# A change to a kernel

A Trainium2 kernel in raw Bass. Each change is traced through the code before it is run; then its result is given, and at the end why.

## The inputs

From the reference program:

~~~python
kernel_name = 'mk_conv_seq_d2_conv_nhwc64_r4_99efa2'
~~~

The reference program's inputs, by name, type and shape:

~~~text
x: float32 [4, 64, 64, 16]
L0_conv_g1: float32 [16]
L0_conv_b1: float32 [16]
L0_conv_g2: float32 [16]
L0_conv_b2: float32 [16]
L0_conv_w_te: float32 [16, 32]
L0_conv_b_te: float32 [32]
L0_conv_w_fc: float32 [64, 64]
L0_conv_b_fc: float32 [64]
L0_conv_w_tp: float32 [32, 16]
L0_conv_b_tp: float32 [16]
L0_conv_w_fe: float32 [16, 32]
L0_conv_b_fe: float32 [32]
L0_conv_w_dw: float32 [3, 3, 1, 32]
L0_conv_b_dw: float32 [32]
L0_conv_w_fp: float32 [32, 16]
L0_conv_b_fp: float32 [16]
L1_conv_w_hidden: float32 [16, 192]
L1_conv_w_qkv: float32 [3, 3, 192, 192]
L1_conv_w_out: float32 [64, 16]
L1_conv_ln1_scale: float32 [16]
L1_conv_ln1_bias: float32 [16]
L1_conv_ln2_scale: float32 [64]
L1_conv_ln2_bias: float32 [64]
~~~

## The kernel

This version passes the check below. Parts that the changes do not touch are left out, as marked.

~~~python
from contextlib import ExitStack
import numpy as np
import concourse.bass as bass
from concourse import mybir
F32, BF16 = mybir.dt.float32, mybir.dt.bfloat16
ACT = mybir.ActivationFunctionType
ALU = mybir.AluOpType
AX = mybir.AxisListType
P = 128
NB, S, C = 4, 64, 16
G2 = NB // 2
H0 = 32
U = S // 2 + 1
S2 = S + 2
HID = 192
CH = HID // 3
SL, NC = 32, 30
TAPS = 9
SLOTS = 8 + 2
PAD_STORES, PART_STORES, CHUNK_LOADS, FIRST_LOADS = 3, 2, 3 + 4, 3 + 1
FULL = P // C
LANES = ((2, 9, 1, 1), (9, 10, 0, 2))
GROUPS = ((0, 3 * C), (3 * C, 3 * C), (6 * C, 2 * C))
UV = U * S
EPS0, EPS1 = 1e-3, 1e-6
NX = 4
NW = S // NX
WJ = NX + 2
KW = WJ * C + WJ
WARM = 7
FPN = 96
def columns(*sizes):
    at, place = 0, {}
    for name, n in sizes:
        place[name] = (at, at + n)
        at += n
    return place, at
FIRST, NFIRST = columns(("f1a", 4 * U), ("f1b", 4 * U), ("mask", 2), ("sign", 1))
MORE, NMORE = columns(("dre", S), ("selre", S), ("selim", S), ("nselim", S), ("ev", 2 * S), ("e2", P), ("ident", P),
                      ("fq", P), ("fk", P), ("inv4", CH))
TAPC, NTAPC = columns(("rep", KW), ("onessel", KW), ("one1", KW))
MIX_BANKS = (7, 3, 4, 0, 1, 5, 6, 7, 3, 4, 0, 1, 5, 7, 3, 4, 0, 1, 5, 7)
F1_GROUPS = [(g, slice(c, min(c + n, C))) for g in range(G2) for c, n in ((0, 3), (3, 3), (6, 3), (9, 3), (12, 2), (14, 2))]
F1_VECTOR, F1_SCALAR = (4, 5, 6, 8, 10), (0, 1, 2, 3, 7, 9, 11)
SPLIT = [(d, w) for w in range(3) for d in range(3) if (d, w) != (2, 2)]
VECS = "b_te b1 g1 b_fc g2 b2 b_dw ln1_scale ln1_bias ln2_scale ln2_bias".split()
WTS, NWTS = columns(("teT", NB * C), ("te", H0), ("fc", 4 * H0), ("fc2", 4 * H0), ("vecs", len(VECS)), ("tp", 2 * C), ("fe", H0),
                    ("bfe", H0), ("dw", 3 * NX * H0), ("wfp", FPN), ("wo", 2 * C), ("b_tp", C), ("b_fp", C), ("hid", 2 * H0))
def constants():
    first, more, taps = np.zeros((P, NFIRST)), np.zeros((P, NMORE)), np.zeros((C, NTAPC))
    def put(name, a):
        for place, k in ((FIRST, first), (MORE, more), (TAPC, taps)):
            if name in place:
                lo, hi = place[name]
                k[:a.shape[0], lo:hi] = a.reshape(a.shape[0], hi - lo)
# ... lines 56 to 88 left out
    pr, pc = np.meshgrid(np.arange(8), np.arange(8), indexing="ij")
    ang = lambda f: 2 * np.pi * (f[0] * pr + f[1] * pc).ravel() / 8
    fr, fi, ir, ii = (np.zeros((32, 64)) for _ in range(4))
    for s, f in enumerate(slots):
        fr[s], fi[s] = np.cos(ang(f)), -np.sin(ang(f))
        ir[s], ii[s] = 2 * np.cos(ang(f)) / 64, -2 * np.sin(ang(f)) / 64
    for s, (f, h) in enumerate(((real[0], real[1]), (real[2], real[3])), start=len(slots)):
        fr[s], fi[s] = np.cos(ang(f)), np.cos(ang(h))
        ir[s], ii[s] = np.cos(ang(f)) / 64, np.cos(ang(h)) / 64
    by_pixel = lambda m: m.reshape(32, 8, 8).transpose(0, 2, 1).reshape(32, 64)
    fr, fi, ir, ii = map(by_pixel, (fr, fi, ir, ii))
    put("fq", np.tile(np.concatenate([fr, fi, fr, fi]).T, (2, 1)))
    put("fk", np.tile(np.concatenate([fr, fi, fi, fr]).T, (2, 1)))
    pair = (np.arange(32) >= len(slots))[:, None]
    put("inv4", np.concatenate([ir, np.where(pair, ii, -ir), np.where(pair, 0, ii), np.where(pair, 0, ii)]))
    put("rep", np.concatenate([np.tile(np.eye(C), (1, WJ)), np.zeros((C, WJ))], 1))
    put("onessel", np.concatenate([np.zeros((C, WJ * C)), np.ones((C, WJ))], 1))
    put("one1", np.concatenate([np.zeros((1, WJ * C)), np.ones((1, WJ))], 1))
    ones = np.zeros((WJ, NW, NB, S2))
    for j in range(WJ):
        for t in range(NW):
            if 0 <= NX * t - 1 + j < S:
                ones[j, t, :, 1:S + 1] = 1
    return [a.astype(np.float32) for a in (first, more, taps, ones.reshape(WJ, -1))]
def laid_out(i):
    w = np.zeros((P, NWTS), np.float32)
    def put(name, a, row=0, at=0):
        lo = WTS[name][0] + at
        w[row:row + a.shape[0], lo:lo + a.shape[1]] = a
# ... lines 118 to 124 left out
    for n, v in enumerate(VECS):
        a = i[("L1_conv_" if v.startswith("ln") else "L0_conv_") + v]
        put("vecs", np.tile(a, copies.get(v, 1))[:, None], at=n)
# ... lines 128 to 147 left out
def two_blocks(nc, x, weights, wqkv, first, more, taps, ones_rows, norm2, out):
    with ExitStack() as ctx:
        def sb(name, shape, dtype=F32):
            return ctx.enter_context(nc.sbuf_tensor(name, shape, dtype))
        def sem(name):
            return ctx.enter_context(nc.semaphore(name))
        psum = ctx.enter_context(nc.psum_tensor("psum", [P, 8 * 512], F32))
        bank = [psum[:, 512 * i:512 * i + 512] for i in range(8)]
        padded = nc.dram_tensor("padded", (SLOTS, C, NB, 8 * S2), F32, kind="Internal").ap()
        parts = nc.dram_tensor("parts", (NB, 8, C, 3, 8 * S2), BF16, kind="Internal").ap()
        kf, km, kt, wt = sb("kf", [P, NFIRST]), sb("km", [P, NMORE]), sb("kt", [C, NTAPC]), sb("wt", [P, NWTS])
        def const(name, rows=P):
            for place, k in ((FIRST, kf), (MORE, km), (TAPC, kt), (WTS, wt)):
                if name in place:
                    lo, hi = place[name]
                    return k[0:min(rows, k.shape[0]), lo:hi]
        def vec(name, rows=P):
            n = WTS["vecs"][0] + VECS.index(name)
            return wt[0:rows, n:n + 1]
# ... lines 167 to 176 left out
        UW = S * S2
# ... lines 178 to 208 left out
        stat = sb("stat", [P, 2, 4, 8])
        flat = lambda a: a[:, :, :, :].rearrange("p g x c -> p (g x c)")
        spare = arena[:, UW:2 * UW]
        kh, pr = spare[:, 0:1024], spare[:, 1024:2048]
        yt = spare[:, 2048:4096].rearrange("p (i e n) -> p i e n", i=4, e=2)
        oc = flat(zp)[:, 0:3 * 512].rearrange("p (i n) -> p i n", i=3)
        oq = flat(zp)[:, 3 * 512:4 * 512]
        qkv = [a.rearrange("p (e t n) -> p e t n", e=2, t=4) for a in
               (spec[:, 0:8 * HID], spec[:, 8 * HID:16 * HID], flat(sq)[:, 0:8 * HID], flat(x1)[:, 0:8 * HID])]
# ... lines 218 to 241 left out
        tr_mm, tr_ev = sem("tr_mm"), sem("tr_ev")
# ... lines 243 to 248 left out
        fk_mm, f_mm, k_ev, prod, o_mm = sem("fk_mm"), sem("f_mm"), sem("k_ev"), sem("prod"), sem("o_mm")
        o_summed, o_centred, o_squared, o_var, o_sd, o_norm, gated = map(sem, "o_summed o_centred o_squared o_var o_sd o_norm gated".split())
        yt_mm, yt_ev, pj_mm, pj_ev, turned_out, out_pool, out_add, out_st = map(sem, "yt_mm yt_ev pj_mm pj_ev turned_out out_pool out_add out_st".split())
# ... lines 252 to 255 left out
        def spans(n):
            return slice(512 * n, min(512 * n + 512, UV))
        def planes(g):
            return sq[:, g].rearrange("p x c -> p (x c)").rearrange("p (c x) -> p c x", c=C)
        def f1_bank(j):
            return bank[(0, 1, 2, 3, 4, 5, 0, 1, 2, 3, 4, 0)[j]]
        def f1_evac(copy, j):
            g, cs = F1_GROUPS[j]
            n = cs.stop - cs.start
            src = f1_bank(j)[:, 0:4 * U * n].rearrange("p (c b u) -> p c b u", c=n, b=4)
            return copy(f1[:, :, 2 * g:2 * g + 2, :, cs].rearrange("p u b r c -> p c (b r) u"), src)
        def mix_bank(n, turn):
            return bank[MIX_BANKS[NB * n + turn]]
        def f2_bank(n):
            return bank[(0, 1, 2, 5, 6)[n]]
        def ht_rows(m):
            return range(8 * m, 8 * m + 8) if m < 3 else (range(24, 28), range(28, 31), range(31, U))[m - 3]
        def ht_bank(m):
            return bank[{3: 3, 5: 4}.get(m, 6)]
        def w_evac(copy, j):
            g, t4 = divmod(j, 4)
            src = bank[t4][0:WJ * C, :].rearrange("p (t b y) -> p t b y", t=4, b=2)
            return copy(uw[0:WJ * C, 4 * t4:4 * t4 + 4, 2 * g:2 * g + 2, 1:S + 1], src)
        def xs(h):
            return slice(S // 2 * h, S // 2 * (h + 1))
        def half_no(k, g, h):
            return 2 * (G2 * k + g) + h + 1
        def parts_ready(b):
            return b + 3 + 2 * (b // 2)
        def part_of(i, b2):
            return tr9[:, b2, i, 1:9, 1:S + 1]
        def part_store(b, s0, s1, lane, t0):
            return (parts[b, s0 - 2:s1 - 2].rearrange("s c i n -> (s c) i n"),
                    tr9[C * lane:C * (lane + s1 - s0), b % 2, :, t0:t0 + 8, :].rearrange("p i t y -> p i (t y)"))
        def left_of(g, b2):
            return xc[:, g].rearrange("p x c -> p (x c)").rearrange("p (b t y) -> p b t y", b=2, t=8)[:, b2]
        def tr_bank(g, i):
            return bank[(0, 6)[g] + i]
        def x1_bank(j):
            return bank[4 + j]
        def where(n):
            j, r = divmod(n, 4)
            w, b2 = divmod(j, 2)
            return w // 2, w % 2, b2, r // 2, r % 2
        def chunk_landed(engine, n):
            g, th, b2, _, _ = where(n)
            if n == 0:
                engine.wait_ge(im_first, 16 * FIRST_LOADS)
            elif n == 4:
                engine.wait_ge(im_second, 16 * CHUNK_LOADS)
            elif n in (2, 6):
                engine.wait_ge(im_ld[n // 4][0], 16 * CHUNK_LOADS)
            elif n % 4 == 0:
                engine.wait_ge(im_ld[b2][th], 16 * CHUNK_LOADS * (g + 1))
        def gather_into(copy, dst, src, e, n):
            g, th, b2, p, yh = where(n)
            for h in range(2):
                a = src[:, 1 - b2, :, 4 * th + 2 * p + h, 4 * e * yh:4 * e * yh + 4 * e].rearrange("p x (t y) -> p t x y", t=4)
                o = copy(dst[:, n % 2, 2 * h:2 * h + 2].rearrange("p a (q x y) -> p (a q) x y", q=2, x=8), a)
            return o
        def gather_tap(copy, n):
            for h in range(2):
                a = tap_rows[:, :, h, 32 * n:32 * n + 32].rearrange("p x (t y) -> p t x y", t=4)
                o = copy(tap_tile[:, n, 2 * h:2 * h + 2].rearrange("p a (q x y) -> p (a q) x y", q=2, x=8), a)
            return o
        def unit_cols(u):
            w, p = divmod(u, 2)
            x0 = 32 * (w % 2) + 16 * p
            return w // 2, slice(x0, x0 + 16)
        def unit_after(i):
            return 2 * (i // 4) + i % 4 - 2 if i >= 0 and i % 4 >= 2 else None
        def v_of(i):
            return qkv[i % 4][:, :, :, 2 * CH:3 * CH].rearrange("p e t c -> p (e t) c")
        def groups(a):
            return a.rearrange("p (t c) -> p t c", t=8)
        def o_bank(i):
            return bank[6]
        def o_half(e):
            return bank[2 + e][:, 0:256]
        def conv_base(n):
            return {0: 4, 2: 6}.get(n, 0)
        def half_banks(e):
            return psum[:, 2048 * (1 - e):2048 * (1 - e) + 1024].rearrange("p (q s n) -> p q s n", q=2, s=2)
        def half_of(a, e):
            return a[:, 512 * e:512 * e + 512].rearrange("p (q n) -> p q n", q=2)
        def yt_bank(i):
            return bank[6 if i == 13 else 7]
        def unit_bank(u):
            return bank[7 if u < 5 else (4, 5, 6)[u - 5]]
        def fin_of(u):
            return fin if u < 6 else fin_last[u - 6]
        def quarter(a, e):
            return a[:, 256 * e:256 * e + 256]
        def add_residual(engine, u):
            g, cols = unit_cols(u)
            res = lambda a: a[:, g, cols, :].rearrange("p (h x) c -> p x h c", h=2)
            return engine.tensor_tensor(res(ot), fin_of(u)[:, 1].rearrange("p (x h c) -> p x h c", x=8, h=2), res(x2), ALU.add)
        def gd_of(j):
            g, t4 = divmod(j, 4)
            return gd[:, 4 * t4:4 * t4 + 4, 2 * g:2 * g + 2, :]
        @block.sync
        def _(sp_):
# ... lines 358 to 372 left out
            for d, part in SPLIT:
                rows = slice(3 * C * part + d, 3 * C * (part + 1), 3) if part < 2 else slice(6 * C + C * d, 6 * C + C * d + C)
                sp_.dma_start(wc9[rows, :], w9s[:, part, :]).then_inc(wc_ld, 16)
            sp_.wait_ge(m2_mm, 5)
            sp_.dma_start(uw[WJ * C:KW, :, :, :].rearrange("p t b y -> p (t b y)"), ones_rows).then_inc(ld_ones, 16)
            def store_padded(b):
                g, b2 = divmod(b, 2)
                sp_.wait_ge(tr_ev, 2 * (g + 1))
                for s0, s1, lane, t0 in ((1, 9, 0, 1), (0, 1, 7, 0), (9, 10, 0, 2)):
                    sp_.dma_start(padded[s0:s1, :, b, :].rearrange("s c n -> (s c) n"),
                                  tr[C * lane:C * (lane + s1 - s0), g, b2, t0:t0 + 8, :].rearrange("p t y -> p (t y)")).then_inc(st_dma[b], 16)
            def store_parts(b):
                sp_.wait_ge(part_dve, parts_ready(b))
                for lane in LANES:
                    sp_.dma_start(*part_store(b, *lane)).then_inc(st9_dma[b], 16)
            def load_taps(b, t0, t1, done):
                at, w = S2 * t0, S2 * (t1 - t0) - 2
                sp_.wait_ge(st_dma[b], 16 * PAD_STORES)
                slots = padded.rearrange("s c b n -> (s c) b n")
                for dy, (row, n) in enumerate(GROUPS):
                    dst = ui[row:row + n, 1 - b % 2].rearrange("p x t y -> p x (t y)")[:, :, at:at + w]
                    src = bass.AP(padded.tensor, slots[0:1, b, dy + at:dy + at + w].offset, [[NB * 8 * S2, n], [C * NB * 8 * S2, 8], [1, w]])
                    sp_.dma_start(dst, src).then_inc(done, 16)
            def load_last(b, t0, t1, done):
                at, w = S2 * t0, S2 * (t1 - t0) - 2
                sp_.wait_ge(st9_dma[b], 16 * PART_STORES)
                tiles = ui9[:, 1 - b % 2].rearrange("p x t y -> p x (t y)")[:, :, at:at + w]
                for group in range(2):
                    sp_.dma_start(tiles[3 * C * group:3 * C * (group + 1)],
                                  parts[b].rearrange("s c i n -> (c i) s n")[:, :, 2 + at:2 + at + w]).then_inc(done, 16)
                for d in range(2):
                    sp_.dma_start(tiles[6 * C + C * d:6 * C + C * d + C],
                                  parts[b, :, :, d].rearrange("s c n -> c s n")[:, :, 2 + at:2 + at + w]).then_inc(done, 16)
            def load_tap():
                slots = padded.rearrange("s c b n -> (s c) b n")
                src = bass.AP(padded.tensor, slots[2 * C:2 * C + 1, 0, 2:2 * S2].offset, [[NB * 8 * S2, C], [C * NB * 8 * S2, 8], [1, 2 * S2 - 2]])
                sp_.wait_ge(w_mm, 8)
                sp_.dma_start(tap_rows.rearrange("p x t y -> p x (t y)")[:, :, 0:2 * S2 - 2], src).then_inc(im_first, 16)
            def load_chunk(g, th, b2):
                load_taps(2 * g + b2, 4 * th, 4 * th + 4, im_ld[b2][th])
                load_last(2 * g + b2, 4 * th, 4 * th + 4, im_ld[b2][th])
# ... lines 414 to 454 left out
            def per_channel(name):
                return const(name).rearrange("p (a c) -> p a c", a=1).broadcast_to([P, S // 2, C])
            pool_links = [0]
            def pool_link(ins_):
                ins_.then_inc(pool_chain, 1)
                pool_links[0] += 1
                pool.wait_ge(pool_chain, pool_links[0])
            def split(left, a, part, signal):
                pool_link(pool.tensor_copy(part[0], a))
                pool_link(pool.tensor_tensor(left, a, part[0], ALU.subtract))
                pool_link(pool.tensor_copy(part[1], left))
                pool.tensor_tensor(part[2], left, part[1], ALU.subtract).then_inc(signal, 1)
# ... lines 467 to 478 left out
            def along(i):
                return ln2[:, i:i + 1, :].broadcast_to([P, 8, CH])
            pool.wait_ge(ld_n2, 16)
            def gate(i):
                y = oc[:, i % 3].rearrange("p (t c) -> p t c", t=8)
                pool.wait_ge(o_norm, i + 1)
                pool_link(pool.tensor_tensor(y, y, along(0), ALU.mult))
                pool_link(pool.tensor_tensor(y, y, along(1), ALU.add))
                pool.tensor_tensor(y, y, v_of(i), ALU.mult).then_inc(gated, 1)
# ... lines 488 to 501 left out
        def _(act):
# ... lines 503 to 505 left out
            def load_table(func):
                act.activation(eps[:, 2 + len(tables):3 + len(tables)], eps[:, 0:1], func)
                tables.append(func)
            def square(k, g, halves=(0, 1)):
                for h in halves:
                    act.wait_ge(centred, half_no(k, g, h))
                    act.activation(sq[:, g, xs(h)], xc[:, g, xs(h)], ACT.Square).then_inc(squared, 1)
            def deviation(k, g, halves=(0, 1)):
                for h in halves:
                    act.wait_ge(var_sum, half_no(k, g, h))
                    act.activation(st[:, g, 2, xs(h)], st[:, g, 1, xs(h)], ACT.Sqrt, bias=eps[:, k // 2:k // 2 + 1],
                                   scale=1.0 / C).then_inc(sd_done, 1)
            def part(g, i, b2):
                if i == 0:
                    act.wait_ge(zero9, 1)
                    act.wait_ge(tr_ev, 2 * g + 2)
                    if g == 1:
                        act.wait_ge(st9_dma[b2], 16 * PART_STORES)
                    act.copy(part_of(0, b2), tr[:, g, b2, 1:9, 1:S + 1]).then_inc(part_act, 1)
                else:
                    act.wait_ge(part_dve, 4 * g + b2 + 1)
                    act.copy(part_of(1, b2), left_of(g, b2)).then_inc(part_act, 1)
            def store_parts():
                act.wait_ge(part_dve, parts_ready(0))
                for lane in LANES:
                    act.dma_start(*part_store(0, *lane)).then_inc(st9_dma[0], 16)
            def gather9(n):
                chunk_landed(act, n)
                if n >= 2:
                    act.wait_ge(qkv_mm, n - 1)
                    gather_into(act.copy, tile9, ui9_pairs, 4, n).then_inc(tiled9, 1)
                else:
                    gather_tap(act.copy, n).then_inc(tiled9, 1)
# ... lines 539 to 574 left out
            act.wait_ge(m2_mm, 5)
            act.copy(hc[:, spans(4)], bank[2][:, 0:UV - spans(4).start]).then_inc(m2_last, 1)
            act.wait_ge(ht_mm, 6)
            act.copy(ht[:, 31:U, :].rearrange("p u n -> p (u n)"), ht_bank(5)[:, 0:2 * S]).then_inc(ht_last, 1)
            for j in (1, 2, 3):
                if j == 2:
                    square(1, 0, (0,))
                act.wait_ge(i1_mm, j + 1)
                act.copy(yy[:, j].rearrange("p q x -> p (q x)"), bank[j][:, :]).then_inc(i1_act, 1)
            deviation(1, 0, (0,))
            square(1, 0, (1,))
            deviation(1, 0, (1,))
            act.wait_ge(m2_mm, 5)
            for h in range(2):
                act.wait_ge(w_mm, h + 1)
                w_evac(act.copy, h).then_inc(w_act, 1)
                square(1, 1, (h,))
            deviation(1, 1)
            for j in (2, 3):
                act.wait_ge(w_mm, j + 1)
                w_evac(act.copy, j).then_inc(w_act, 1)
            load_table(ACT.Gelu)
            for g in range(G2):
# ... lines 598 to 615 left out
                if g == 0:
                    for j in (4, 5):
                        act.wait_ge(w_mm, j + 1)
                        w_evac(act.copy, j).then_inc(w_act, 1)
                square(2, g, (1,))
                if g == 0:
                    deviation(2, 0)
            def root(i):
                act.wait_ge(o_var, i + 1)
                act.activation(stat[:, i % 2, 2, :], stat[:, i % 2, 1, :], ACT.Sqrt, bias=eps[:, 1:2], scale=1.0 / CH).then_inc(o_sd, 1)
            def turned(i):
                act.wait_ge(yt_mm, i + 1)
                if i >= 4:
                    act.wait_ge(pj_mm, unit_after(i - 2 if i % 4 < 2 else i - 4) + 1)
                act.copy(yt[:, i % 4].rearrange("p e n -> p (e n)"), yt_bank(i)[:, :]).then_inc(yt_ev, 1)
            def conv_out(n):
                act.wait_ge(qkv_mm, n + 1)
                if n >= 8:
                    act.wait_ge(gated, n // 2 - 3)
                act.copy(qkv[n // 2 % 4][:, n % 2].rearrange("p (a t) c -> p a (t c)", a=2),
                         psum[:, 512 * conv_base(n):512 * conv_base(n) + 1024].rearrange("p (a n) -> p a n", a=2)[:, :, 0:2 * HID]).then_inc(qkv_ev, 1)
            def k_out(i):
                act.wait_ge(fk_mm, i + 1)
                if i >= 1:
                    act.wait_ge(prod, i)
                act.copy(kh, psum[:, 2048:3072]).then_inc(k_ev, 1)
            def k_out_half(e):
                act.wait_ge(f_mm, 16 + e)
                act.wait_ge(prod, 15)
                act.copy(half_of(kh, e), half_banks(e)[:, :, 1, :]).then_inc(k_ev, 1)
            def o_square(i):
                act.wait_ge(o_centred, i + 1)
                if i >= 1:
                    act.wait_ge(o_var, i)
                act.activation(oq, oc[:, i % 3], ACT.Square).then_inc(o_squared, 1)
            def o_square_half(e):
                act.wait_ge(o_centred, 16 + e)
                act.activation(quarter(oq_last, e), quarter(oc[:, 0], e), ACT.Square).then_inc(o_squared, 1)
            def unit_out(u):
                act.wait_ge(pj_mm, u + 1)
                if 1 <= u < 6:
                    act.wait_ge(out_add, u)
                act.copy(fin_of(u)[:, 0].rearrange("p (x s y) -> p x s y", x=8, s=4),
                         unit_bank(u)[:, 0:256].rearrange("p (s x y) -> p x s y", s=4, x=8)).then_inc(pj_ev, 1)
            for s in range(16):
                if s >= 2:
                    o_square(s - 2)
                conv_out(2 * s)
                if s == 0:
                    deviation(2, 1)
                if s >= 2:
                    root(s - 2)
                if s >= 1:
                    k_out(s - 1)
                if s < 15 and s != 1:
                    gather9(2 * s + 2)
                u = unit_after(s - 4)
                if u is not None and u < 5:
                    unit_out(u)
                conv_out(2 * s + 1)
                if s == 1:
                    gather9(4)
                if 3 <= s < 15:
                    turned(s - 3)
                if s < 15:
                    gather9(2 * s + 3)
                if s == 1:
                    part(1, 0, 0)
                    part(1, 0, 1)
                if s in (4, 5):
                    part(1, 1, s - 4)
            k_out_half(0)
            k_out_half(1)
# ... lines 689 to 694 left out
            act.wait_ge(vt_mm, 2)
            act.activation(kh, psum[:, 0:1024], ACT.Copy, scale=vec("ln2_bias")).then_inc(vt_ev, 1)
            turned(13)
            unit_out(5)
# ... lines 699 to 701 left out
        def _(dve):
            done = [0]
            def link(ins_):
                ins_.then_inc(chain, 1)
                done[0] += 1
                dve.wait_ge(chain, done[0])
            def bc(a):
                return a.rearrange("p (x a) -> p x a", a=1).broadcast_to([P, S // 2, C])
            def centre(g, h, src):
                link(dve.tensor_reduce(out=st[:, g, 0, xs(h)], in_=src[:, g, xs(h)], axis=AX.X, op=ALU.add))
                spread(g, h, src)
            def spread(g, h, src):
                dve.scalar_tensor_tensor(out=xc[:, g, xs(h)], in0=bc(st[:, g, 0, xs(h)]), scalar=-1.0 / C, in1=src[:, g, xs(h)],
                                         op0=ALU.mult, op1=ALU.add).then_inc(centred, 1)
            def variance(k, g, halves=(0, 1)):
                for h in halves:
                    dve.wait_ge(squared, half_no(k, g, h))
                    dve.tensor_reduce(out=st[:, g, 1, xs(h)], in_=sq[:, g, xs(h)], axis=AX.X, op=ALU.add).then_inc(var_sum, 1)
            def normalise(k, g, dst, halves=(0, 1)):
                for h in halves:
                    dve.wait_ge(sd_done, half_no(k, g, h))
                    link(dve.reciprocal(st[:, g, 3, xs(h)], st[:, g, 2, xs(h)]))
                    dve.tensor_tensor(dst[:, xs(h)], xc[:, g, xs(h)], bc(st[:, g, 3, xs(h)]), ALU.mult).then_inc(z_done, 1)
            def split(g, i, images=(0, 1)):
                dve.wait_ge(tr_mm, 2 * g + 2)
                for b2 in images:
                    dve.wait_ge(part_act, 4 * g + 2 * i + b2 + 1)
                    if i == 0:
                        dve.tensor_tensor(left_of(g, b2), tr[:, g, b2, 1:9, 1:S + 1], part_of(0, b2), ALU.subtract).then_inc(part_dve, 1)
                    else:
                        dve.tensor_tensor(part_of(2, b2), left_of(g, b2), part_of(1, b2), ALU.subtract).then_inc(part_dve, 1)
            def bordered(g):
                for i in range(2):
                    dve.wait_ge(tr_mm, 2 * g + i + 1)
                    dve.tensor_scalar(tr[:, g, :, 1 + 4 * i:5 + 4 * i, 1:S + 1], tr_bank(g, i)[:, :].rearrange("p (t b y) -> p b t y", t=4, b=2),
                                      vec("ln1_scale"), vec("ln1_bias"), ALU.mult, ALU.add).then_inc(tr_ev, 1)
            def gather(n):
                chunk_landed(dve, n)
                if n >= 2:
                    dve.wait_ge(qkv_mm, n - 1)
                gather_into(dve.tensor_copy, tile, ui, 8, n).then_inc(tiled, 1)
# ... lines 743 to 780 left out
            def x1_add(j):
                g, xh = divmod(j, 2)
                cols = slice(32 * xh, 32 * xh + 32)
                dve.wait_ge(i2_mm, j + 1)
                dve.tensor_tensor(x1[:, g, cols, :], x1_bank(j)[:, :].rearrange("p (c x) -> p x c", c=C),
                                  xt[:, g, cols, :], ALU.add).then_inc(x1_done, 1)
                dve.wait_ge(x1_done, j + 1)
            dve.wait_ge(xb_done, 2)
# ... lines 789 to 805 left out
            for g in range(G2):
                for j in range(4 * g, 4 * g + 4):
# ... lines 808 to 814 left out
                    dve.tensor_tensor(tx(x2), bank[j][:, 0:4 * FPN].rearrange("p (t n) -> p t n", t=4)[:, :, 0:NX * C],
                                      tx(x1), ALU.add).then_inc(x2_done, 1)
                    if j == 7:
                        gather(1)
# ... lines 819 to 823 left out
                if g == 0:
# ... lines 825 to 833 left out
                    w_evac(dve.tensor_copy, 7).then_inc(w_dve, 1)
                    split(0, 1, (1,))
            def per_group(a):
                return a.rearrange("p (t a) -> p t a", a=1).broadcast_to([P, 8, CH])
            def product(i):
                dve.wait_ge(k_ev, i + 1)
                dve.wait_ge(f_mm, i + 1)
                if i >= 1:
                    dve.wait_ge(o_mm, i)
                dve.tensor_tensor(pr, psum[:, 1024:2048], kh, ALU.mult).then_inc(prod, 1)
            def product_half(e):
                dve.wait_ge(k_ev, 16 + e)
                dve.wait_ge(f_mm, 16 + e)
                dve.tensor_tensor(half_of(pr_last, e), half_banks(e)[:, :, 0, :], half_of(kh, e), ALU.mult).then_inc(prod, 1)
            def o_sum(i):
                dve.wait_ge(o_mm, i + 1)
                dve.tensor_reduce(out=stat[:, i % 2, 0, :], in_=groups(o_bank(i)), axis=AX.X, op=ALU.add).then_inc(o_summed, 1)
            def o_centre(i):
                if i >= 3:
                    dve.wait_ge(yt_mm, i - 2)
                dve.wait_ge(o_summed, i + 1)
                dve.scalar_tensor_tensor(out=groups(oc[:, i % 3]), in0=per_group(stat[:, i % 2, 0, :]), scalar=-1.0 / CH, in1=groups(o_bank(i)),
                                         op0=ALU.mult, op1=ALU.add).then_inc(o_centred, 1)
            def o_centre_half(e):
                src, total = o_half(e).rearrange("p (t c) -> p t c", t=4), stat[:, 1, 0, 4 * e:4 * e + 4]
                dve.wait_ge(o_mm, 16 + e)
                dve.tensor_reduce(out=total, in_=src, axis=AX.X, op=ALU.add).then_inc(o_summed, 1)
                dve.wait_ge(yt_mm, 13)
                dve.wait_ge(o_summed, 16 + e)
                dve.scalar_tensor_tensor(out=groups(oc[:, 0])[:, 4 * e:4 * e + 4], scalar=-1.0 / CH, in1=src, op0=ALU.mult, op1=ALU.add,
                                         in0=total.rearrange("p (t a) -> p t a", a=1).broadcast_to([P, 4, CH])).then_inc(o_centred, 1)
            def o_variance(i):
                dve.wait_ge(o_squared, i + 1 if i < 15 else 17)
                dve.tensor_reduce(out=stat[:, i % 2, 1, :], in_=groups(oq if i < 15 else oq_last), axis=AX.X, op=ALU.add).then_inc(o_var, 1)
            def o_scale(i):
                y, s = groups(oc[:, i % 3]), stat[:, i % 2]
                dve.wait_ge(o_sd, i + 1)
                link(dve.reciprocal(s[:, 3, :], s[:, 2, :]))
                dve.tensor_tensor(y, y, per_group(s[:, 3, :]), ALU.mult).then_inc(o_norm, 1)
            def o_scale_last(i, pieces):
                y, s = groups(oc[:, i % 3]), stat[:, i % 2]
                dve.wait_ge(o_sd, i + 1)
                link(dve.reciprocal(s[:, 3, :], s[:, 2, :]))
                for n, gs in enumerate(pieces):
                    dve.wait_ge(weighed, i - 13 + n)
                    dve.tensor_tensor(y[:, gs], y[:, gs], per_group(s[:, 3, :])[:, gs], ALU.mult).then_inc(weighted, 1)
            def out_turn(u):
                dve.wait_ge(pj_ev, u + 1)
                dve.transpose(fin_of(u)[:, 1], fin_of(u)[:, 0]).then_inc(turned_out, 1)
            def finish(u):
                out_turn(u)
                dve.wait_ge(turned_out, u + 1)
                add_residual(dve, u).then_inc(out_add, 1)
            def turned_last(out, src, bias, n):
                dve.wait_ge(last_mm, n)
                dve.wait_ge(vt_ev, 1)
                dve.scalar_tensor_tensor(out=out, in0=src, scalar=vec("ln2_scale"), in1=bias, op0=ALU.mult, op1=ALU.add).then_inc(last_ev, 1)
            for s in range(16):
                if s >= 2:
# ... lines 893 to 934 left out
        def _(pe):
            mm = pe.matmul
            def keep_warm(times, a, free=6, cols=512):
                for _ in range(times):
                    mm(bank[free][:, 0:cols], a[:, 0:P], a[:, 0:cols], start=True, stop=True)
# ... lines 940 to 948 left out
            def depthwise_weights():
                pe.wait_ge(ld_taps, 16)
                pe.wait_ge(fe_ready, 2)
                mm(bank[7][0:KW, 0:H0], const("rep", C), feg[:, :], start=True, stop=False)
                mm(bank[7][0:KW, 0:H0], brep[:, :], const("fe", C), start=False, stop=False)
                mm(bank[7][0:KW, 0:H0], const("one1", 1), const("bfe", 1), start=False, stop=True).then_inc(dw_w_mm, 1)
            def conv_weights():
                pe.wait_ge(ld_q, 16)
                hid = const("hid", HID // 2).rearrange("p (q n) -> p q n", q=2)
                for j in range(4):
                    for q in range(2):
                        last = mm(bank[6][32 * j:32 * j + 32, 0:2 * HID], hid[:, q, :], wq[:, q, 2 * j:2 * j + 2, :].rearrange("p t n -> p (t n)"),
                           start=(q == 0), stop=(q == 1))
                last.then_inc(wfold_mm, 1)
            def conv_weights_last():
                hid = const("hid", HID // 2).rearrange("p (q n) -> p q n", q=2)
                for q in range(2):
                    last = mm(bank[5][0:32, 0:HID], hid[:, q, :], wq[:, q, FULL, :], start=(q == 0), stop=(q == 1))
                last.then_inc(wc_mm, 1)
# ... lines 968 to 1017 left out
            def mix2(n):
                w = spans(n).stop - spans(n).start
                pe.wait_ge(gelu1, NB * n + NB)
                if n >= 1:
                    pe.wait_ge(m2_ev, n)
                for b in range(NB):
                    last = mm(bank[2][H0 * b:H0 * b + H0, 0:w], wmix2[:, :], gl[:, n % 2, b, 0:w], start=True, stop=True)
                last.then_inc(m2_mm, 1)
            def mix1(n):
                w = spans(n).stop - spans(n).start
                for b in range(NB):
                    rows = slice(H0 * b, H0 * b + H0)
                    at = NB * n + b
                    if MIX_BANKS[at] in MIX_BANKS[:at]:
                        pe.wait_ge(gelu1, max(i for i in range(at) if MIX_BANKS[i] == MIX_BANKS[at]) + 1)
                    mm(mix_bank(n, b)[:, 0:w], wmix1[rows].rearrange("p s n -> p (s n)"), sp[rows, spans(n)],
                       start=True, stop=True).then_inc(m1_mm, 1)
# ... lines 1035 to 1051 left out
            def inverse_x(g):
                for j in range(2 * g, 2 * g + 2):
                    for c in range(8):
                        for b2 in range(2):
                            col = C * (2 * g + b2) + 8 * (j % 2) + c
                            for part in range(2):
                                at = 64 * b2 + 32 * part
                                last = mm(bank[j][at:at + 32, S * c:S * c + S], ht[:, part:part + 32, col],
                                          const("ev")[:, S * part:S * part + S], start=True, stop=True)
                    last.then_inc(i1_mm, 1)
            def inverse_y(g):
                pe.wait_ge(i1_dve, 1)
                pe.wait_ge(i1_act, 1 + 2 * g)
                for j in range(2 * g, 2 * g + 2):
                    cols = slice(32 * (j % 2), 32 * (j % 2) + 32)
                    src = yy[:, 2 * g:2 * g + 2, :, cols].rearrange("p j q x -> p (j q) x")
                    mm(x1_bank(j)[:, :], const("e2"), src, start=True, stop=True).then_inc(i2_mm, 1)
# ... lines 1069 to 1074 left out
            def windows(g, quads=range(4)):
                for t4 in quads:
                    pe.wait_ge(z_done, half_no(1, g, min(t4, 1)))
                    if g == 1:
                        pe.wait_ge(x2_done, t4 + 1)
                    for t in range(4):
                        x0 = NX * (4 * t4 + t)
                        last = pe.transpose(bank[t4][0:WJ * C, P * t:P * t + P], zp[:, g, x0:x0 + WJ, :].rearrange("p x c -> p (x c)"),
                                            const("ident"))
                    last.then_inc(w_mm, 1)
# ... lines 1085 to 1101 left out
            def project(j):
                g, t4 = divmod(j, 4)
                pe.wait_ge(gelu2, j + 1)
                for t in range(4):
                    last = mm(bank[j][:, FPN * t:FPN * (t + 1)], gd[:, 4 * t4 + t, 2 * g:2 * g + 2, :].rearrange("p b y -> p (b y)"),
                              const("wfp"), start=True, stop=True)
                last.then_inc(fp_mm, 1)
            def channel_major(g):
                for i in range(2):
                    pe.wait_ge(z_done, half_no(2, g, i))
                    for t in range(4):
                        x0 = 8 * (4 * i + t)
                        last = pe.transpose(tr_bank(g, i)[:, P * t:P * t + P], xc[:, g, x0:x0 + 8, :].rearrange("p x c -> p (x c)"), const("ident"))
                    last.then_inc(tr_mm, 1)
# ... lines 1116 to 1133 left out
            for j in range(5, 8):
                project(j)
            pe.wait_ge(tr_ev, 2)
            pe.wait_ge(wc_ld, 16 * (FULL + len(SPLIT)))
            def conv(n):
                pe.wait_ge(tiled, n + 1)
                if n in (0, 2):
                    pe.wait_ge(x2_done, 6 + n)
                if n >= 3:
                    pe.wait_ge(qkv_ev, 2 if n == 3 else n)
                last_tap = (tap_tile, w9[:, 0]) if n < 2 else (tile9_bf, wc9[:, :])
                for first, stationary, moving in ((True, tile, wc[:, :]), (False, *last_tap)):
                    if not first:
                        pe.wait_ge(tiled9, n + 1)
                    for a in range(2):
                        for h in range(2):
                            last = mm(bank[conv_base(n) + a][:, HID * h:HID * h + HID], stationary[:, n % 2, 2 * h + a, :], moving,
                                      start=first and h == 0, stop=not first, skip_group_check=True)
                last.then_inc(qkv_mm, 1)
            def forward(i):
                pe.wait_ge(qkv_ev, 2 * i + 2)
                pe.wait_ge(x2_done, 8)
                if i >= 1:
                    pe.wait_ge(prod, i)
                for part, name, signal in ((1, "fk", fk_mm), (0, "fq", f_mm)):
                    for q in range(2):
                        rows = slice(64 * q, 64 * q + 64)
                        src = qkv[i % 4][rows, :, :, CH * part:CH * part + CH].rearrange("p e t c -> p (e t) c")
                        last = mm(bank[2 + 2 * part + q][:, :], const(name)[rows], src, start=True, stop=True)
                    last.then_inc(signal, 1)
            def forward_half(e):
                pe.wait_ge(qkv_ev, 31 + e)
                if e == 0:
                    pe.wait_ge(k_ev, 15)
                for part, name in enumerate(("fq", "fk")):
                    for q in range(2):
                        rows = slice(64 * q, 64 * q + 64)
                        last = mm(half_banks(e)[:, q, part, :], const(name)[rows], qkv[3][rows, e, :, CH * part:CH * part + CH], start=True, stop=True)
                last.then_inc(f_mm, 1)
            def inverse(i):
                pe.wait_ge(prod, i + 1)
                if i == 0:
                    pe.wait_ge(tr_ev, 3)
                else:
                    pe.wait_ge(o_centred, i)
                for q in range(2):
                    last = mm(o_bank(i)[64 * q:64 * q + 64, :], const("inv4"), pr[:, 512 * q:512 * q + 512], start=True, stop=True)
                last.then_inc(o_mm, 1)
            def inverse_half(e):
                pe.wait_ge(prod, 16 + e)
                for q in range(2):
                    last = mm(o_half(e)[64 * q:64 * q + 64], const("inv4"), half_of(pr_last, e)[:, q, :], start=True, stop=True)
                last.then_inc(o_mm, 1)
            def turn(i):
                if i == 0:
                    pe.wait_ge(tr_ev, 4)
                else:
                    pe.wait_ge(yt_ev, min(i, 12))
                    if i == 13:
                        pe.wait_ge(o_centred, 15)
                    elif i < 12 and unit_after(i - 1) is not None:
                        pe.wait_ge(pj_ev, unit_after(i - 1) + 1)
                pe.wait_ge(gated, i + 1)
                for t in range(4):
                    last = pe.transpose(yt_bank(i)[:, P * t:P * t + P], oc[:, i % 3, P * t:P * t + P], const("ident"))
                last.then_inc(yt_mm, 1)
            def turn_v(i):
                if i == 14:
                    pe.wait_ge(prod, 17)
                for j in range(8):
                    t, h = divmod(j, 2)
                    last = mm(bank[i - 14][64 * h:64 * h + 64, P * t:P * t + P], qkv[i % 4][:, j // 4, j % 4, 2 * CH:3 * CH], const("ident"),
                              start=True, stop=True)
                last.then_inc(vt_mm, 1)
            def turn_last(i, ts, to, n):
                pe.wait_ge(weighted, n)
                for t in ts:
                    last = pe.transpose(to[:, P * (t - ts[0]):P * (t - ts[0]) + P], oc[:, i % 3, P * t:P * t + P], const("ident"))
                last.then_inc(last_mm, 1)
            def unit(u):
                p = u % 2
                pe.wait_ge(yt_ev, 4 * (u // 2) + p + 3)
                if 1 <= u < 5:
                    pe.wait_ge(pj_ev, u)
                for b2 in range(2):
                    for e in range(2):
                        q = 2 * b2 + e
                        last = mm(unit_bank(u)[32 * q:32 * q + 32, 0:256], const("wo"), yt[:, 2 * b2 + p, e, :], start=True, stop=True)
                last.then_inc(pj_mm, 1)
            def unit_first(u):
                pe.wait_ge(yt_ev, 7 + u)
                for e in range(2):
                    mm(unit_bank(u)[32 * e:32 * e + 32, 0:256], const("wo"), yt[:, u - 6, e, :], start=True, stop=True)
            def unit_last(u):
                pe.wait_ge(last_ev, 1 if u == 6 else 3)
                for e in range(2):
                    last = mm(unit_bank(u)[64 + 32 * e:64 + 32 * e + 32, 0:256], const("wo"), yt[:, u - 4, e, :], start=True, stop=True)
                last.then_inc(pj_mm, 1)
            for s in range(16):
                conv(2 * s)
                if s >= 1:
                    forward(s - 1)
                u = unit_after(s - 4)
                if u is not None and u < 5:
                    unit(u)
                if s == 1:
                    pe.wait_ge(qkv_ev, 3)
                    channel_major(1)
                conv(2 * s + 1)
                if 3 <= s < 15:
                    turn(s - 3)
                if 1 <= s < 15:
                    inverse(s - 1)
            forward_half(0)
            inverse(14)
            forward_half(1)
            inverse_half(0)
            turn(12)
            inverse_half(1)
            turn_v(14)
            turn_v(15)
            unit(5)
            turn(13)
# ... lines 1257 to 1262 left out
_INS = ['x', 'L0_conv_g1', 'L0_conv_b1', 'L0_conv_g2', 'L0_conv_b2', 'L0_conv_w_te', 'L0_conv_b_te', 'L0_conv_w_fc',
# ... lines 1264 to 1266 left out
def kernel(**inputs):
# ... lines 1268 to 1274 left out
    args = [nc.dram_tensor(name, a.shape, F32, kind="ExternalInput").ap() for name, a in arrays.items()]
    out = nc.dram_tensor("out", (NB, S, S, C), F32, kind="ExternalOutput").ap()
# ... lines 1277 to 1280 left out
~~~

## The check

Each version is built for the chip and then run in the instruction-level simulator with its race detector on. The run must end, and the outputs must be finite and agree with the reference within bounds. A version can fail by a data race, a semaphore race, a deadlock, NaN or inf, wrong values, a read of memory that it has not written, or a refusal by the build. The simulator fills memory that was never written with NaN and refuses most reads of bytes that still belong to an earlier tile.

## Change 1, to the kernel above

~~~diff
--- before.py
+++ after.py
@@ -37,7 +37,7 @@
     return place, at
 FIRST, NFIRST = columns(("f1a", 4 * U), ("f1b", 4 * U), ("mask", 2), ("sign", 1))
 MORE, NMORE = columns(("dre", S), ("selre", S), ("selim", S), ("nselim", S), ("ev", 2 * S), ("e2", P), ("ident", P),
-                      ("fq", P), ("fk", P), ("inv4", CH))
+                      ("fq", P), ("fk", P), ("inv4", CH), ("inv8", 2 * CH))
 TAPC, NTAPC = columns(("rep", KW), ("onessel", KW), ("one1", KW))
 MIX_BANKS = (7, 3, 4, 0, 1, 5, 6, 7, 3, 4, 0, 1, 5, 7, 3, 4, 0, 1, 5, 7)
 F1_GROUPS = [(g, slice(c, min(c + n, C))) for g in range(G2) for c, n in ((0, 3), (3, 3), (6, 3), (9, 3), (12, 2), (14, 2))]
@@ -100,7 +100,9 @@
     put("fq", np.tile(np.concatenate([fr, fi, fr, fi]).T, (2, 1)))
     put("fk", np.tile(np.concatenate([fr, fi, fi, fr]).T, (2, 1)))
     pair = (np.arange(32) >= len(slots))[:, None]
-    put("inv4", np.concatenate([ir, np.where(pair, ii, -ir), np.where(pair, 0, ii), np.where(pair, 0, ii)]))
+    inv4 = np.concatenate([ir, np.where(pair, ii, -ir), np.where(pair, 0, ii), np.where(pair, 0, ii)])
+    put("inv4", inv4)
+    put("inv8", np.tile(np.concatenate([inv4[0:64], inv4[64:128]], 1), (2, 1)))
     put("rep", np.concatenate([np.tile(np.eye(C), (1, WJ)), np.zeros((C, WJ))], 1))
     put("onessel", np.concatenate([np.zeros((C, WJ * C)), np.ones((C, WJ))], 1))
     put("one1", np.concatenate([np.zeros((1, WJ * C)), np.ones((1, WJ))], 1))
@@ -328,8 +330,8 @@
             return qkv[i % 4][:, :, :, 2 * CH:3 * CH].rearrange("p e t c -> p (e t) c")
         def groups(a):
             return a.rearrange("p (t c) -> p t c", t=8)
-        def o_bank(i):
-            return bank[6]
+        o_all = psum[:, 3072 + 256:3072 + 768]
+        turn_halves = psum[:, 3072:4096].rearrange("p (a n) -> p a n", a=4)[:, 0:4:3, :]
         def o_half(e):
             return bank[2 + e][:, 0:256]
         def conv_base(n):
@@ -338,10 +340,10 @@
             return psum[:, 2048 * (1 - e):2048 * (1 - e) + 1024].rearrange("p (q s n) -> p q s n", q=2, s=2)
         def half_of(a, e):
             return a[:, 512 * e:512 * e + 512].rearrange("p (q n) -> p q n", q=2)
-        def yt_bank(i):
-            return bank[6 if i == 13 else 7]
+        def turned_of(i):
+            return bank[6].rearrange("p (a n) -> p a n", a=2) if i == 13 else turn_halves
         def unit_bank(u):
-            return bank[7 if u < 5 else (4, 5, 6)[u - 5]]
+            return bank[2][:, 256:512] if u < 5 else bank[(4, 5, 6)[u - 5]]
         def fin_of(u):
             return fin if u < 6 else fin_last[u - 6]
         def quarter(a, e):
@@ -627,7 +629,7 @@
                 act.wait_ge(yt_mm, i + 1)
                 if i >= 4:
                     act.wait_ge(pj_mm, unit_after(i - 2 if i % 4 < 2 else i - 4) + 1)
-                act.copy(yt[:, i % 4].rearrange("p e n -> p (e n)"), yt_bank(i)[:, :]).then_inc(yt_ev, 1)
+                act.copy(yt[:, i % 4], turned_of(i)).then_inc(yt_ev, 1)
             def conv_out(n):
                 act.wait_ge(qkv_mm, n + 1)
                 if n >= 8:
@@ -658,6 +660,9 @@
                 act.copy(fin_of(u)[:, 0].rearrange("p (x s y) -> p x s y", x=8, s=4),
                          unit_bank(u)[:, 0:256].rearrange("p (s x y) -> p x s y", s=4, x=8)).then_inc(pj_ev, 1)
             for s in range(16):
+                u = unit_after(s - 4)
+                if u is not None and u < 5:
+                    unit_out(u)
                 if s >= 2:
                     o_square(s - 2)
                 conv_out(2 * s)
@@ -667,16 +672,13 @@
                     root(s - 2)
                 if s >= 1:
                     k_out(s - 1)
+                if 3 <= s < 15:
+                    turned(s - 3)
                 if s < 15 and s != 1:
                     gather9(2 * s + 2)
-                u = unit_after(s - 4)
-                if u is not None and u < 5:
-                    unit_out(u)
                 conv_out(2 * s + 1)
                 if s == 1:
                     gather9(4)
-                if 3 <= s < 15:
-                    turned(s - 3)
                 if s < 15:
                     gather9(2 * s + 3)
                 if s == 1:
@@ -840,19 +842,20 @@
                 dve.wait_ge(f_mm, i + 1)
                 if i >= 1:
                     dve.wait_ge(o_mm, i)
-                dve.tensor_tensor(pr, psum[:, 1024:2048], kh, ALU.mult).then_inc(prod, 1)
+                four = lambda a: a.rearrange("p (q s n) -> p q s n", q=2, s=2)
+                dve.tensor_tensor(four(pr), four(psum[:, 1024:2048])[:, :, 0:1, :].broadcast_to([P, 2, 2, 256]), four(kh), ALU.mult).then_inc(prod, 1)
             def product_half(e):
                 dve.wait_ge(k_ev, 16 + e)
                 dve.wait_ge(f_mm, 16 + e)
                 dve.tensor_tensor(half_of(pr_last, e), half_banks(e)[:, :, 0, :], half_of(kh, e), ALU.mult).then_inc(prod, 1)
             def o_sum(i):
                 dve.wait_ge(o_mm, i + 1)
-                dve.tensor_reduce(out=stat[:, i % 2, 0, :], in_=groups(o_bank(i)), axis=AX.X, op=ALU.add).then_inc(o_summed, 1)
+                dve.tensor_reduce(out=stat[:, i % 2, 0, :], in_=groups(o_all), axis=AX.X, op=ALU.add).then_inc(o_summed, 1)
             def o_centre(i):
                 if i >= 3:
                     dve.wait_ge(yt_mm, i - 2)
                 dve.wait_ge(o_summed, i + 1)
-                dve.scalar_tensor_tensor(out=groups(oc[:, i % 3]), in0=per_group(stat[:, i % 2, 0, :]), scalar=-1.0 / CH, in1=groups(o_bank(i)),
+                dve.scalar_tensor_tensor(out=groups(oc[:, i % 3]), in0=per_group(stat[:, i % 2, 0, :]), scalar=-1.0 / CH, in1=groups(o_all),
                                          op0=ALU.mult, op1=ALU.add).then_inc(o_centred, 1)
             def o_centre_half(e):
                 src, total = o_half(e).rearrange("p (t c) -> p t c", t=4), stat[:, 1, 0, 4 * e:4 * e + 4]
@@ -1155,11 +1158,16 @@
                 pe.wait_ge(x2_done, 8)
                 if i >= 1:
                     pe.wait_ge(prod, i)
-                for part, name, signal in ((1, "fk", fk_mm), (0, "fq", f_mm)):
-                    for q in range(2):
-                        rows = slice(64 * q, 64 * q + 64)
-                        src = qkv[i % 4][rows, :, :, CH * part:CH * part + CH].rearrange("p e t c -> p (e t) c")
-                        last = mm(bank[2 + 2 * part + q][:, :], const(name)[rows], src, start=True, stop=True)
+                u = unit_after(i - 3)
+                if u is not None and u < 5:
+                    pe.wait_ge(pj_ev, u + 1)
+                for part, name, swaps, signal in ((1, "fk", 2, fk_mm), (0, "fq", 1, f_mm)):
+                    for s in range(swaps):
+                        for e in range(2):
+                            for q in range(2):
+                                rows = slice(64 * q, 64 * q + 64)
+                                last = mm(bank[2 + 2 * part + q][64 * e:64 * e + 64, 256 * s:256 * s + 256], const(name)[rows, 64 * s:64 * s + 64],
+                                          qkv[i % 4][rows, e, :, CH * part:CH * part + CH], start=True, stop=True)
                     last.then_inc(signal, 1)
             def forward_half(e):
                 pe.wait_ge(qkv_ev, 31 + e)
@@ -1173,11 +1181,17 @@
             def inverse(i):
                 pe.wait_ge(prod, i + 1)
                 if i == 0:
-                    pe.wait_ge(tr_ev, 3)
+                    pe.wait_ge(tr_ev, 4)
                 else:
                     pe.wait_ge(o_centred, i)
-                for q in range(2):
-                    last = mm(o_bank(i)[64 * q:64 * q + 64, :], const("inv4"), pr[:, 512 * q:512 * q + 512], start=True, stop=True)
+                if 2 <= i < 14:
+                    pe.wait_ge(yt_ev, i - 1)
+                for s in range(2):
+                    for q in range(2):
+                        for e in range(2):
+                            rows = slice(64 * e, 64 * e + 64)
+                            last = mm(o_all[64 * q:64 * q + 64, 256 * e:256 * e + 256], const("inv8")[rows, 64 * s:64 * s + 64],
+                                      pr[rows, 512 * q + 256 * s:512 * q + 256 * s + 256], start=(s == 0), stop=(s == 1))
                 last.then_inc(o_mm, 1)
             def inverse_half(e):
                 pe.wait_ge(prod, 16 + e)
@@ -1185,17 +1199,12 @@
                     last = mm(o_half(e)[64 * q:64 * q + 64], const("inv4"), half_of(pr_last, e)[:, q, :], start=True, stop=True)
                 last.then_inc(o_mm, 1)
             def turn(i):
-                if i == 0:
-                    pe.wait_ge(tr_ev, 4)
-                else:
-                    pe.wait_ge(yt_ev, min(i, 12))
-                    if i == 13:
-                        pe.wait_ge(o_centred, 15)
-                    elif i < 12 and unit_after(i - 1) is not None:
-                        pe.wait_ge(pj_ev, unit_after(i - 1) + 1)
+                pe.wait_ge(o_centred, min(i + 2, 15))
                 pe.wait_ge(gated, i + 1)
+                if i == 13:
+                    pe.wait_ge(yt_ev, 13)
                 for t in range(4):
-                    last = pe.transpose(yt_bank(i)[:, P * t:P * t + P], oc[:, i % 3, P * t:P * t + P], const("ident"))
+                    last = pe.transpose(turned_of(i)[:, t // 2, P * (t % 2):P * (t % 2) + P], oc[:, i % 3, P * t:P * t + P], const("ident"))
                 last.then_inc(yt_mm, 1)
             def turn_v(i):
                 if i == 14:
@@ -1207,6 +1216,7 @@
                 last.then_inc(vt_mm, 1)
             def turn_last(i, ts, to, n):
                 pe.wait_ge(weighted, n)
+                pe.wait_ge(yt_ev, 13)
                 for t in ts:
                     last = pe.transpose(to[:, P * (t - ts[0]):P * (t - ts[0]) + P], oc[:, i % 3, P * t:P * t + P], const("ident"))
                 last.then_inc(last_mm, 1)
@@ -1233,17 +1243,17 @@
                 conv(2 * s)
                 if s >= 1:
                     forward(s - 1)
-                u = unit_after(s - 4)
-                if u is not None and u < 5:
-                    unit(u)
+                if 3 <= s < 15:
+                    turn(s - 3)
                 if s == 1:
                     pe.wait_ge(qkv_ev, 3)
                     channel_major(1)
                 conv(2 * s + 1)
-                if 3 <= s < 15:
-                    turn(s - 3)
                 if 1 <= s < 15:
                     inverse(s - 1)
+                u = unit_after(s - 3)
+                if u is not None and u < 5:
+                    unit(u)
             forward_half(0)
             inverse(14)
             forward_half(1)
~~~

### Trace

1. Hunks in order.
- `MORE` gains `("inv8", 2 * CH)`, 128 columns of `km`; `put("inv8", ...)` fills it, and `inv4` stays.
- `o_bank` becomes `o_all`: bank 6 columns 256..511 and bank 7 columns 0..255. `turn_halves` is bank 6 columns 0..255 and bank 7 columns 256..511.
- `yt_bank` becomes `turned_of`; units 0..4 move to bank 2 columns 256..511.
- ACT: `turned` reads `turned_of`; `unit_out` goes to the head of a trip, and `turned` goes ahead of `gather9(2 * s + 2)`.
- DVE: `product` broadcasts q; `o_sum` and `o_centre` read `o_all`.
- PE: `forward` is split by s, e, q with a `pj_ev` wait. `inverse` uses `inv8`, waits `tr_ev` 4 and `yt_ev` i-1. `turn` waits `o_centred` min(i+2, 15). `turn_last` waits `yt_ev` 13. In the loop, `turn` moves up and `unit` moves to the end.

2. Does `inv8` hold the right numbers? `np.concatenate([inv4[0:64], inv4[64:128]], 1)` is 64 by 128, and tiling gives 128 by 128, matching 2*CH with CH = 64. It adds 512 bytes per partition. The SBUF total cannot be formed from the printed lines.

3. Is the mathematics kept? `fk` columns 0..63 are [fr, fi], 64..127 are [fi, fr]; `fq` columns 0..63 are [fr, fi]. For s=0 the product rows are QrKr, QiKi; for s=1 they are QrKi, QiKr. Those are `inv4` rows 0..63 and 64..127. `inverse` sums s=0 and s=1 into columns 256e, the former (e t c) order. The values agree.

4. Do operands and accumulation hold? In `product`, in0 is PSUM [P, 2, 2, 256] with a zero step on s, three free dims, and kh is SBUF, so only one PSUM tensor is read. In `inverse`, row tile e writes bank 6 for e=0 and bank 7 for e=1, so different row tiles never share a bank; q selects different quadrants. Each bank and quadrant has one open group, so `start=(s == 0)` clears no other group's bits. In `forward`, row tile q likewise owns bank 2+2·part+q. `stationary` is 64 by 64 and moving is 64 by 256. These accesses are legal.

5. Bank 2: can `unit` collide with `product`? In trip s, `inverse(s-1)` waits `prod` s, so `product(s-1)` has finished reading before `unit` is issued. First unit: `unit_after(2)` = 0 at s=5, needing `yt_ev` 3, supplied by `turned(2)` in ACT trip 5. ACT reads it at s=6, and `forward(5)` first waits `pj_ev` 1, since `unit_after(5 - 3)` = 0. Last unit: u=4 at s=13, read at s=14, with `forward(13)` waiting `pj_ev` 5. Both ends are held by waits.

6. Can the ACT move hang? `unit_out(0)` at s=6 needs `pj_mm` 1 from PE trip 5, whose inputs come from ACT trip 5. `unit_out(1)` at s=7 needs `out_add` 1; the producing position is in left-out lines, so no cycle can be shown. `turned(4)` at s=7 needs `pj_mm` 1 from s=5. `turn` before `conv(2s+1)` needs `o_centred` s-1 and `gated` s-2, whose DVE loop order is also left out.

7. Early banks 6 and 7: `conv(2)` writes them, `pe.wait_ge(qkv_ev, 3)` precedes `channel_major(1)`, and `bordered(1)` reads both. `inverse(0)` now waits `tr_ev` 4, both reads. `bordered` emits its two increments back to back after both `tr_mm` increments, so this adds no cycle of its own.

8. Banks 6 and 7 in the loop: are O reads, turn writes and ACT reads mutually ordered? At s=3, `inverse(1)` is the newest inverse; `turn(0)` waits `o_centred` 2, meaning `o_centre(1)` is done. Then `inverse(2)` waits `yt_ev` 1. At s=8, the newest is `inverse(6)`; `turn(5)` waits `o_centred` 7, and `inverse(7)` waits `yt_ev` 6. At s=14, the newest is `inverse(12)`; `turn(11)` waits `o_centred` 13, and `inverse(13)` waits `yt_ev` 12. In the loop, `turn(i)` follows an `inverse(i+1)` that, from i=1 on, waited for the preceding `turned`. The i+2 threshold fits because only `inverse(i+1)` precedes `turn(i)`.

9. Does it fit the tail? Trip 15 issues neither turn nor inverse. The order is `forward_half(0)`, `inverse(14)`, `forward_half(1)`, `inverse_half(0)`, `turn(12)`. `inverse(14)` writes `o_all` in banks 6 and 7, and `o_sum(14)` and `o_centre(14)` read it. For i=12 the wait is `o_centred` min(14, 15) = 14, which is `o_centre(13)` only; `inverse(14)` already required that. Completion of `o_centre(14)` would be 15. So `turn(12)` may write bank 6 columns 0..255 and bank 7 columns 256..511 while DVE reads the other halves. The Trainium skill's PSUM page says a different address in the same bank and quadrant still collides between TensorE writes and VectorE reads.

10. Does another wait cover it? `gated` 13 comes from `gate(12)`, which depends on `o_norm` 13, not on the O of 14. `inverse_half(0)` waits `prod` 16 from `product_half(0)`, whose inputs are `k_ev` 16 and `f_mm` 16; neither depends on `o_centre(14)`. Only DVE program order, with `o_centre(14)` ahead of `product_half(0)`, would close it, and that tail is left out. A printed hint: the old `turn(13)` carried an explicit `o_centred` 15 although `turn_v(14)` before it waits `prod` 17, which would be redundant if `o_centre(14)` preceded the product halves. The old `turn(12)` wrote bank 7 alone, away from O in bank 6, so it never needed this wait.

11. Rest of the tail: `turn(13)` waits `o_centred` 15 and `yt_ev` 13 before bank 6. `inverse_half` writes banks 2 and 3 after `prod` 16, which ACT's queue position places after `unit_out(4)`. `turn_last` gains `yt_ev` 13.

12. Weighing: values, shapes, loop banks and accumulation hold. The one printed gap is `turn(12)` against `o_sum(14)` and `o_centre(14)` in banks 6 and 7, unless unseen DVE order closes it. A hang through the moved ACT or PE waits ranks lower. The forecast is a PSUM bank conflict with no ordering semaphore.

Verdict before the run: it fails with a data race (chance of passing: 36 in 100).

### Result

The version failed with a data race.

~~~text
PsumBankConflict: PSUM bank conflict (core 0): PE WRITE(psum) and the earlier DVE READ(psum) both use PSUM bank 6, partitions 0-31, and nothing orders them: the earlier instruction is DVE instruction #273 and engine PE is only synchronized with DVE instructions through #272.
Prior Instruction I-1521 : DVE TensorReduce wait:S[o_mm]>=15 out=[dt.float32@stat_set:[[64, 128], [1, 8]]] in=[dt.float32@psum_set+3328:[[4096, 128], [64, 8], [1, 64]]] op=AluOpType.add axis=AxisListType.X  update:S[o_summed]++1
Current Instruction I-3061 :  PE Matmult wait:S[gated]>=13 out=[dt.float32@psum_set+3072:[[4096, 128], [1, 128]]] in=[dt.float32@km_set+512:[[1088, 128], [1, 128]], dt.float32@zp_set:[[2112, 128], [1, 128]]] start_tensor_calc=True stop_tensor_calc=True is_transpose=True tile_size=(128, 128) tile_position=(0, 0) 
~~~

## Trying a fix

Step 9 found it: `turn(12)`, the PE write at `psum_set+3072` with `S[gated]>=13`, lacks `o_centred` 15. DVE #273 is `o_sum(14)`, `S[o_mm]>=15`, reading `psum_set+3328` in bank 6; PE is synchronized only through #272. The threshold must reach 15 once `i` is 12.

~~~diff
--- before.py
+++ after.py
@@ -1200,5 +1200,5 @@
                 last.then_inc(o_mm, 1)
             def turn(i):
-                pe.wait_ge(o_centred, min(i + 2, 15))
+                pe.wait_ge(o_centred, i + 2 if i < 12 else 15)
                 pe.wait_ge(gated, i + 1)
                 if i == 13:
~~~

Count 15 is `o_centre(14)`, which follows `o_sum(14)` through `o_summed` 15, so both DVE reads of banks 6 and 7 end before `turn(12)` writes. Their inputs, `inverse(14)` and `turn(11)`, are issued earlier on PE, so the wait closes no printed cycle. The left-out DVE tail could still hold an item ahead of `o_centre(14)` that needs `turn(12)`, and a later conflict in `turn_last` may have been hidden. Both look less likely than a pass. Chance of passing: 84 in 100.

The patched version passed the check.

The run confirms that `o_centred` 15 orders `turn(12)` behind DVE's reads of `o_all`, and that the left-out DVE tail, about which the forecast could only guess, holds nothing that turns this wait into a deadlock. No conflict in `turn_last` showed. The patch cures the fault. It gives up the overlap of `turn(12)` with those reads, and the PE calls issued behind `turn(12)` wait as well. The patched version was not run on a chip.

## Why change 1 failed

The rule is in the Trainium skill's PSUM page: a TensorE write and a VectorE read in one bank and quadrant collide even at different addresses. On a chip an overlap in time raises the collision error and spoils reads; whether the two overlap there is not run. Before the change `yt_bank(12)` gave bank 7 while O sat in bank 6, so the placement in separate banks protected these lines without a wait.

The trace in hindsight. The forecast was right, and step 9 decided it.

One detail of step 7 is false: `bordered` waits for one `tr_mm` increment before each of its two `tr_ev` increments, not for both before the first. Its conclusion stands, since `channel_major(1)` issues both `tr_mm` increments ahead of `inverse(0)`.

Step 10 left open whether DVE program order puts `o_centre(14)` ahead of `product_half(0)`. The result settles it: PE had passed the wait for `prod` 16, and that wait does not cover `o_sum(14)`, so neither `o_sum(14)` nor the `o_centre(14)` that waits for it comes ahead of `product_half(0)`. The message names only `o_sum(14)`; the second read of step 9 stands in the same banks and is just as unordered.

Steps 6 and 11 rested partly on left-out lines. The patched version keeps the moved ACT and PE calls and differs from the failing one in this wait alone, so the hang doubted in step 6 does not occur in the simulator.

To carry over. When PSUM buffers are re-packed so that two of them share a bank, recheck each wait by bank and quadrant, and recount it for tail calls whose issue order differs from the loop's: here one more `inverse` precedes `turn(12)` than the `i + 2` count assumes.
